# Two-layer graph network: gated message passing, then basis-decomposed relational convolution

A Trainium2 kernel in raw Bass, and a series of changes to it. Each change is traced through the code, then its result is given.

After the vector engine and ACT normalise `x` for `h_dram`, the vector and tensor engines order the 50000 edges twice, by source group and by destination group of 512 nodes, using one-hot matmuls that count, rank and place them into 392 columns of 128 slots. Each layer then runs 98 turns: the Pool engine gathers node rows into two buffers, the tensor engine transposes them and forms messages in `p_out`, ACT and the vector engine finish `msg`, and one-hot matmuls sum `msg` per node into `p_run`, which the vector engine adds to the table `T`. Between the layers, blocks of `T` are averaged, added to `x`, normalised and stored, and the self-loop product replaces the sums. The second layer's sums pass through a maximum with zero and are added to the stored `x1`. Explicit semaphores order all engines, and the vector engine waits on semaphores that it raises itself, chiefly `vdone`, between dependent instructions.

## The inputs

The reference program's inputs, by name, type and shape:

~~~text
x: float32 [50000, 64]
src: int32 [50000]
dst: int32 [50000]
edge_type_32: int32 [50000]
L0_gnn_W1: float32 [128, 64]
L0_gnn_b1: float32 [64]
L0_gnn_W2: float32 [64, 64]
L0_gnn_b2: float32 [64]
L0_gnn_Wg: float32 [64, 64]
L0_gnn_bg: float32 [64]
L1_gnn_coeff: float32 [32, 8]
L1_gnn_W: float32 [8, 64, 64]
L1_gnn_h_bias: float32 [64]
L1_gnn_loop_weight: float32 [64, 64]
~~~

## The kernel

This version passes the check below.

~~~python
from contextlib import ExitStack
import concourse.bass as bass
from concourse import mybir
ALU = mybir.AluOpType
ACT = mybir.ActivationFunctionType
AX = mybir.AxisListType
F32 = mybir.dt.float32
F16 = mybir.dt.float16
BF16 = mybir.dt.bfloat16
I32 = mybir.dt.int32
ds = bass.ds
N = 50000
E = 50000
D = 64
RELS, BASES = 32, 8
P = 128
R = 4
GN = P * R
NG = -(-N // GN)
LASTP = (N - (NG - 1) * GN) // R
EP, ET = 125, 400
TG = 4
SG = ET // TG
NT = NG * TG
ES = NT // TG
STEPS = ES + NG - 1
W = D + 1
EPS = 1e-5
NB = NG // 2
BT = 2 * R
assert EP * ET == E and NT * P >= E and ES == NG and NB * 2 == NG and (N - (NG - 1) * GN) % R == 0
def gnn_kernel(nc, x, src, dst, etype, w1, b1, w2, b2, wg, bg, coeff, wb, hbias, loopw, out):
    with ExitStack() as ctx:
        def sb(name, shape, dt=F32):
            return ctx.enter_context(nc.sbuf_tensor(name, shape, dt))
        def ps(name, dt=F32, cols=512):
            return ctx.enter_context(nc.psum_tensor(name, [P, cols], dt))
        def sem(name):
            return ctx.enter_context(nc.semaphore(name))
        h_dram = nc.dram_tensor("h_rows", [N, D], F32)
        h1_dram = nc.dram_tensor("h1_rows", [N, D], F32)
        x1_dram = nc.dram_tensor("x1_rows", [N, D], F32)
        T = sb("node_table", [P, NG, R, W])
        iota512 = sb("iota512", [P, GN])
        iota16 = sb("iota16", [P, NT], F16)
        iota_i = sb("iota_i", [P, GN], I32)
        rel3 = sb("rel3", [P, 3 * RELS], F16)
        group_base = sb("group_base", [P, NG])
        ident = sb("ident", [P, P])
        ident16 = sb("ident16", [P, P], F16)
        tri = sb("tri", [P, P], F16)
        trc = sb("trc", [P, P], F16)
        ones16 = sb("ones16", [P, P], F16)
        ones32 = sb("ones32", [P, P])
        zero16 = sb("zero16", [P, 512], F16)
        eps = sb("eps", [P, 1])
        e_src = sb("e_src", [EP, ET], I32)
        e_dst = sb("e_dst", [EP, ET], I32)
        e_typ = sb("e_typ", [EP, ET], I32)
        e_tmp = sb("e_tmp", [EP, ET], I32)
        e_tm2 = sb("e_tm2", [EP, ET], I32)
        e_tm3 = sb("e_tm3", [EP, ET], I32)
        part = [sb(f"part{c}", [EP, ET]) for c in range(4)]
        key = [sb(f"key{s}", [EP, ET]) for s in range(2)]
        pos_f = sb("pos_f", [EP, ET])
        place_hi = sb("place_hi", [EP, ET])
        place_lo = sb("place_lo", [EP, ET])
        key_hot = [sb(f"key_hot{b}", [EP, TG, NG], F16) for b in range(2)]
        junk = sb("junk", [EP, TG, NG])
        rank4 = sb("rank4", [EP, TG])
        totals = sb("totals", [P, NG])
        starts = sb("starts", [P, NG])
        hi_hot = [sb(f"hi_hot{b}", [EP, NT], F16) for b in range(2)]
        lo_hot = [sb(f"lo_hot{b}", [EP, 4, P], F16) for b in range(2)]
        dec = [sb(f"dec{c}", [P, NT]) for c in range(3)]
        dec_i = [sb(f"dec_i{c}", [P, NT], I32) for c in range(2)]
        node = [sb(f"segment_node{s}", [P, NT]) for s in range(2)]
        srt_src = [sb(f"sorted_src{s}", [P, NT + 2 * TG], I32) for s in range(2)]
        srt_dst = sb("sorted_dst", [P, NT + 2 * TG], I32)
        srt_typ = sb("sorted_typ", [P, NT])
        first_group = [sb(f"first_group{s}", [1, ES + 1], I32) for s in range(2)]
        idx = [sb(f"idx{b}", [P, 2, TG], I32) for b in range(2)]
        rows = [sb(f"rows{b}", [P, TG, 2, D]) for b in range(2)]
        rowsT = sb("rowsT", [P, TG * P])
        hidT = sb("hidT", [D + 1, TG * P])
        gate = sb("gate", [P, TG, D])
        msg = sb("msg", [P, TG, W])
        hot = [sb(f"hot{b}", [P, R, P]) for b in range(2)]
        rel_hot = sb("rel_hot", [P, TG, 3 * RELS], F16)
        rel_hotT = sb("rel_hotT", [3 * RELS, TG * P], BF16)
        scaled = [sb(f"scaled{c}", [P, TG * P]) for c in range(4)]
        xb = [sb(f"xb{b}", [P, BT, D]) for b in range(2)]
        hb = [sb(f"hb{b}", [P, BT, D]) for b in range(2)]
        x1b = [sb(f"x1b{b}", [P, BT, D]) for b in range(2)]
        cen = sb("cen", [P, BT, D])
        sq = sb("sq", [P, BT, D])
        hbT = sb("hbT", [P, 512])
        st = sb("st", [P, 6, BT])
        w1s = sb("w1s", [2 * D, D])
        b1s = sb("b1s", [D, 1])
        w2s = sb("w2s", [D + 1, 2 * D])
        w2T = sb("w2T", [D, D + 1])
        wgs = sb("wgs", [D, D])
        bgs = sb("bgs", [D + 1, D])
        c3 = sb("c3", [3 * RELS, BASES])
        c3r = sb("c3r", [3 * RELS, BASES])
        c3b = [sb(f"c3b{k}", [3 * RELS, BASES], BF16) for k in range(3)]
        cpart = sb("cpart", [3 * RELS, BASES], BF16)
        crep = sb("crep", [3 * RELS, BASES, D], BF16)
        wbs = sb("wbs", [P, 4, D])
        loop2 = sb("loop2", [P, P])
        hbias_s = sb("hbias_s", [P, D])
        pk = [ps(f"pk{i}") for i in range(4)]
        p_run = ps("p_run")
        p_tr = ps("p_tr")
        p_mm = ps("p_mm")
        p_out = ps("p_out")
        p_tr16 = p_mm[:, :].bitcast(F16)
        step_sum = p_run[:, 0:R * W].rearrange("p (r w) -> p r w", w=W)
        consts = sem("consts")
        loaded_edges = sem("loaded_edges")
        loaded_w = sem("loaded_w")
        vdone = sem("vector_done")
        wprep = sem("weights_prepared")
        w2_turned = sem("w2_turned")
        w2_copied = sem("w2_copied")
        w2_folded = sem("w2_folded")
        weights_ready = sem("weights_ready")
        key_ready = [sem(f"key_hot_ready{b}") for b in range(2)]
        key_used = [sem(f"key_hot_used{b}") for b in range(2)]
        starts_ready = sem("starts_ready")
        ranks_ready = sem("ranks_ready")
        ranks_read = sem("ranks_read")
        place_ready = [sem(f"place_hot_ready{b}") for b in range(2)]
        place_used = [sem(f"place_hot_used{b}") for b in range(2)]
        pieces_read = sem("pieces_read")
        x_loaded = [sem(f"x_loaded{b}") for b in range(2)]
        centred = sem("centred")
        squared = sem("squared")
        var_ready = sem("var_ready")
        dev_ready = sem("dev_ready")
        hb_ready = [sem(f"hb_ready{b}") for b in range(2)]
        hb_stored = [sem(f"hb_stored{b}") for b in range(2)]
        h1_turned = sem("h1_turned")
        h1_copied = sem("h1_copied")
        looped = sem("looped")
        loop_added = sem("loop_added")
        sorted_ready = sem("sorted_ready")
        idx_ready = [sem(f"idx_ready{b}") for b in range(2)]
        gathered = [sem(f"gathered{b}") for b in range(2)]
        gathers_started = sem("gathers_started")
        doubled = sem("rows_doubled")
        rows_turned = sem("rows_turned")
        turned_copied = sem("turned_copied")
        hid_ready = sem("hid_ready")
        hidT_ready = sem("hidT_ready")
        pre_ready = sem("pre_ready")
        gate_ready = sem("gate_ready")
        msg_ready = sem("msg_ready")
        rel_ready = sem("rel_ready")
        rel_turned = sem("rel_turned")
        relT_ready = sem("relT_ready")
        cof_ready = sem("cof_ready")
        scaled_ready = sem("scaled_ready")
        edge_out = sem("edge_out")
        hot_ready = [sem(f"hot_ready{b}") for b in range(2)]
        hot_used = [sem(f"hot_used{b}") for b in range(2)]
        step_added = sem("step_added")
        out_ready = [sem(f"out_ready{b}") for b in range(2)]
        out_stored = [sem(f"out_stored{b}") for b in range(2)]
        block = ctx.enter_context(nc.Block())
        def blocks(ap):
            full = ap[0:(NG - 2) * GN, :].rearrange("(g p r) f -> g p (r f)", p=P, r=R)
            return full
        def block_dma(eng, dram, tile, q, load, signal):
            t = tile[:, :, :].rearrange("p (g r) f -> p g (r f)", g=2)
            if q is not None:
                d = blocks(dram)[ds(q * 2, 2)].rearrange("g p x -> p g x")
                pairs = [(d, t)]
            else:
                lo = (NG - 2) * GN
                d0 = dram[lo:lo + GN, :].rearrange("(p r) f -> p (r f)", r=R)
                d1 = dram[lo + GN:N, :].rearrange("(p r) f -> p (r f)", r=R)
                pairs = [(d0, t[:, 0, :]), (d1, t[0:LASTP, 1, :])]
            for d, s in pairs:
                a, b = (s, d) if load else (d, s)
                eng.dma_start(a, b).then_inc(signal, 16)
        PAIRS = (NB - 1) // 2
        assert PAIRS * 2 + 1 == NB
        def over_blocks(eng, body):
            with eng.Fori(0, PAIRS) as i:
                for b in range(2):
                    body(i * 2 + b, b, i)
            body(None, 0, PAIRS)
        def moved(q, uses):
            return (uses + 1) * 16 if q is not None else uses * 16 + 32
        def moved_pass(b):
            return PAIRS * 16 + (0 if b else 32)
        class Chain:
            def __init__(self, eng, signal):
                self.eng, self.signal, self.base, self.n = eng, signal, 0, 0
            def __call__(self, ins):
                ins.then_inc(self.signal, 1)
                self.n += 1
                self.eng.wait_ge(self.signal, self.base + self.n)
            def loop(self, i, per):
                self.base, self.at, self.n = self.fixed + i * per, self.fixed, 0
            def enter(self):
                self.fixed = self.base + self.n
            def leave(self, turns, per):
                assert self.n == per, (self.n, per)
                self.base, self.n = self.fixed + turns * per, 0
        @block.sync
        def _(sp):
            for t, a in ((e_src, src), (e_dst, dst), (e_typ, etype)):
                sp.dma_start(t[:, :], a.rearrange("(p t) -> p t", p=EP)).then_inc(loaded_edges, 16)
            n = 0
            for t, a in ((w1s[:, :], w1), (b1s[:, :], b1.rearrange("(p o) -> p o", o=1)),
                         (w2s[0:D, 0:D], w2), (w2s[D:D + 1, 0:D], b2.rearrange("(o f) -> o f", o=1)),
                         (wgs[:, :], wg),
                         (c3[0:RELS, :], coeff), (c3[RELS:2 * RELS, :], coeff), (c3[2 * RELS:3 * RELS, :], coeff),
                         (wbs[:, :, :], wb.rearrange("b f o -> (b f) o").rearrange("(c p) o -> p c o", p=P)),
                         (hbias_s[:, :], hbias.rearrange("(o f) -> o f", o=1).broadcast_to([P, D]))):
                sp.dma_start(t, a).then_inc(loaded_w, 16)
                n += 16
            sp.wait_ge(wprep, 3)
            sp.dma_start(loop2[0:D, 0:D], loopw).then_inc(loaded_w, 16)
            sp.dma_start(loop2[D:P, D:P], loopw).then_inc(loaded_w, 16)
            sp.dma_start(bgs[D:D + 1, :], bg.rearrange("(o f) -> o f", o=1)).then_inc(loaded_w, 16)
            def load(dram, read, before):
                def body(q, b, uses):
                    sp.wait_ge(read[b], before * (PAIRS + 1 - b) + uses)
                    block_dma(sp, dram, xb[b], q, True, x_loaded[b])
                over_blocks(sp, body)
            load(x, hb_ready, 0)
            load(x, hb_ready, 1)
            for b in range(2):
                sp.wait_ge(hb_ready[b], 2 * (PAIRS + 1 - b))
                sp.wait_ge(hb_stored[b], 3 * moved_pass(b))
            load(x1_dram, out_ready, 0)
        @block.gpsimd
        def _(pool):
            pool.memset(iota_i[:, 0:1], 0).then_inc(consts, 1)
            nc.gpsimd.iota(iota512[:, :], [[1, R], [R, P]], base=0, channel_multiplier=0,
                           allow_small_or_imprecise_dtypes=True).then_inc(consts, 1)
            nc.gpsimd.iota(iota16[:, :], [[1, NT]], base=0, channel_multiplier=0,
                           allow_small_or_imprecise_dtypes=True).then_inc(consts, 1)
            nc.gpsimd.iota(rel3[:, :], [[0, 3], [1, RELS]], base=0, channel_multiplier=0,
                           allow_small_or_imprecise_dtypes=True).then_inc(consts, 1)
            nc.gpsimd.iota(group_base[:, :], [[GN, NG]], base=0, channel_multiplier=0,
                           allow_small_or_imprecise_dtypes=True).then_inc(consts, 1)
            nc.gpsimd.iota(ones32[:, :], [[1, P]], base=0, channel_multiplier=-1,
                           allow_small_or_imprecise_dtypes=True).then_inc(consts, 1)
            def store_h(q, b, uses):
                pool.wait_ge(hb_ready[b], uses + 1)
                block_dma(pool, h_dram, hb[b], q, False, hb_stored[b])
            over_blocks(pool, store_h)
            def gathers(layer, base, used, used_before):
                table = h_dram if layer == 0 else h1_dram
                per = 2 if layer == 0 else 1
                with pool.Fori(0, ES // 2) as i:
                    for b in range(2):
                        pool.wait_ge(idx_ready[b], base + i + 1)
                        pool.wait_ge(used, used_before + i * 2 + b)
                        pool.sem_inc(gathers_started, 1)
                        for u in range(TG):
                            for e in range(per):
                                pool.indirect_dma_start(
                                    out=rows[b][:, u, e, :], out_offset=None, in_=table[:, :],
                                    in_offset=bass.IndirectOffsetOnAxis(ap=idx[b][:, e, u:u + 1], axis=0)).then_inc(gathered[b], 16)
            for b in range(2):
                pool.wait_ge(hb_stored[b], moved_pass(b))
            pool.sem_inc(rows_turned, 1)
            gathers(0, 0, rows_turned, 0)
            def store_x1h1(q, b, uses):
                pool.wait_ge(hb_ready[b], (PAIRS + 1 - b) + uses + 1)
                block_dma(pool, x1_dram, x1b[b], q, False, hb_stored[b])
                block_dma(pool, h1_dram, hb[b], q, False, hb_stored[b])
            over_blocks(pool, store_x1h1)
            for b in range(2):
                pool.wait_ge(hb_stored[b], 3 * moved_pass(b))
            pool.wait_ge(rows_turned, ES + 1)
            gathers(1, ES // 2 + 1, rows_turned, ES)
            def store_out(q, b, uses):
                pool.wait_ge(out_ready[b], uses + 1)
                block_dma(pool, out, hb[b], q, False, out_stored[b])
            over_blocks(pool, store_out)
            for b in range(2):
                pool.wait_ge(out_stored[b], moved_pass(b))
        @block.scalar
        def _(act):
            act.wait_ge(w2_turned, 1)
            nc.scalar.activation(w2T[:, :], p_tr[0:D, 0:D + 1], ACT.Copy).then_inc(w2_copied, 1)
            act.wait_ge(wprep, 3)
            def norm(base):
                def body(q, b, uses):
                    c = base + (uses * 2 + b if q is not None else NB - 1)
                    act.wait_ge(centred, c + 1)
                    nc.scalar.activation(sq[:, :, :], cen[:, :, :], ACT.Square).then_inc(squared, 1)
                    act.wait_ge(var_ready, c + 1)
                    nc.scalar.activation(st[:, 3, :], st[:, 2, :], ACT.Sqrt, bias=eps[:, 0:1],
                                         scale=1.0 / D).then_inc(dev_ready, 1)
                    if base:
                        act.wait_ge(h1_turned, c - NB + 1)
                        nc.scalar.activation(hbT[:, :], p_tr[:, :], ACT.Copy).then_inc(h1_copied, 1)
                return body
            over_blocks(act, norm(0))
            with act.Fori(0, ES) as s:
                act.wait_ge(rows_turned, s + 2)
                nc.scalar.activation(rowsT[:, :], p_tr[:, :], ACT.Copy).then_inc(turned_copied, 1)
                act.wait_ge(hid_ready, s + 1)
                nc.scalar.activation(hidT[0:D, :], p_mm[0:D, :], ACT.Relu, bias=b1s[:, 0:1]).then_inc(hidT_ready, 1)
                act.wait_ge(pre_ready, s + 1)
                nc.scalar.activation(gate[:, :, :], p_out[:, :].rearrange("p (u e f) -> p u e f", u=TG, e=2)[:, :, 1, :],
                                     ACT.Sigmoid).then_inc(gate_ready, 1)
                act.wait_ge(msg_ready, s + 1)
            over_blocks(act, norm(NB))
            with act.Fori(0, ES // 2) as i:
                for b in range(2):
                    s = i * 2 + b
                    act.wait_ge(gathered[b], 16 * TG * (2 * (ES // 2) + i + 1))
                    nc.scalar.activation(rows[b][:, :, 1, :], rows[b][:, :, 0, :], ACT.Copy).then_inc(doubled, 1)
                    act.wait_ge(rel_turned, s + 1)
                    nc.scalar.activation(rel_hotT[:, :], p_tr16[0:3 * RELS, 0:TG * P], ACT.Copy).then_inc(relT_ready, 1)
                    act.wait_ge(rows_turned, ES + s + 2)
                    nc.scalar.activation(rowsT[:, :], p_tr[:, :], ACT.Copy).then_inc(turned_copied, 1)
                    act.wait_ge(edge_out, s + 1)
                    nc.scalar.activation(msg[:, :, 0:D],
                                         p_out[:, 0:TG * D].rearrange("p (u f) -> p u f", u=TG),
                                         ACT.Copy).then_inc(msg_ready, 1)
        @block.tensor
        def _(pe):
            mm = nc.tensor.matmul
            pe.wait_ge(loaded_w, 13 * 16)
            pe.wait_ge(wprep, 3)
            nc.tensor.transpose(p_tr[0:D, 0:D + 1], w2s[:, 0:D], ident[0:D + 1, 0:D + 1]).then_inc(w2_turned, 1)
            pe.wait_ge(w2_copied, 1)
            mm(p_mm[0:D + 1, 0:D], w2T[:, :], wgs[:, :], start=True, stop=True).then_inc(w2_folded, 1)
            def zero(bank, cols):
                return mm(bank[:, 0:cols], zero16[0:EP, 0:P], zero16[0:EP, 0:cols], start=True, stop=False,
                          skip_group_check=True)
            def add(out_, lhsT, rhs):
                return mm(out_, lhsT, rhs, start=False, stop=False, skip_group_check=True)
            def sort(s):
                zero(p_run, NG)
                with pe.Fori(0, SG // 2) as i:
                    for b in range(2):
                        pe.wait_ge(key_ready[b], 2 * s * (SG // 2) + i + 1)
                        for u in range(TG):
                            m = add(p_run[:, 0:NG], ones16[0:EP, :], key_hot[b][:, u, :])
                        m.then_inc(key_used[b], 1)
                pe.wait_ge(starts_ready, s + 1)
                for u in range(TG):
                    mm(p_run[:, u * NG:(u + 1) * NG], ones32[0:1, :], starts[0:1, :], start=(u == 0), stop=False,
                       skip_group_check=True)
                def slot(u):
                    return p_run[:, u * NG:(u + 1) * NG]
                with pe.Fori(0, SG // 2) as i:
                    for b in range(2):
                        pe.wait_ge(key_ready[b], (2 * s + 1) * (SG // 2) + i + 1)
                        m = add(p_run[:, 0:TG * NG], tri[0:EP, :], key_hot[b][:, :, :].rearrange("p u g -> p (u g)"))
                        for u in range(TG):
                            for v in range(u):
                                m = add(slot(u), ones16[0:EP, :], key_hot[b][:, v, :])
                        m.then_inc(ranks_ready, 1)
                        pe.wait_ge(ranks_read, s * SG + i * 2 + b + 1)
                        m = add(p_run[:, 0:TG * NG], trc[0:EP, :], key_hot[b][:, :, :].rearrange("p u g -> p (u g)"))
                        for u in range(TG):
                            for v in range(u + 1, TG):
                                m = add(slot(u), ones16[0:EP, :], key_hot[b][:, v, :])
                        m.then_inc(key_used[b], 1)
                if s:
                    pe.wait_ge(pieces_read, s)
                for c in range(3 + s):
                    zero(pk[c], NT)
                with pe.Fori(0, ET // 2) as i:
                    for b in range(2):
                        pe.wait_ge(place_ready[b], s * (ET // 2) + i + 1)
                        for c in range(3 + s):
                            m = add(pk[c][:, 0:NT], lo_hot[b][:, c, :], hi_hot[b][:, :])
                        m.then_inc(place_used[b], 1)
            sort(0)
            sort(1)
            pe.wait_ge(sorted_ready, 1)
            def steps(layer, s):
                g0 = pe.value_load(first_group[layer][0:1, ds(s, 1)], min_val=0, max_val=NG - 1)
                g1 = pe.value_load(first_group[layer][0:1, ds(s + 1, 1)], min_val=0, max_val=NG - 1)
                with pe.Fori(g0, g1 + 1) as g:
                    pe.wait_ge(msg_ready, layer * ES + s + 1)
                    k = s + g + layer * STEPS
                    pe.wait_ge(step_added, k)
                    for u in range(TG):
                        pe.wait_ge(hot_ready[u % 2], k * 2 + u // 2 + 1)
                        for r in range(R):
                            m = mm(step_sum[:, r, :], hot[u % 2][:, r, :], msg[:, u, :],
                                   start=(u == 0 and r == 0), stop=(u == TG - 1 and r == R - 1),
                                   skip_group_check=True)
                        m.then_inc(hot_used[u % 2], 1)
            pe.wait_ge(weights_ready, 1)
            with pe.Fori(0, ES // 2) as i:
                for b in range(2):
                    s = i * 2 + b
                    pe.wait_ge(gathered[b], 2 * 16 * TG * (i + 1))
                    pe.wait_ge(turned_copied, s)
                    for u in range(TG):
                        m = nc.tensor.transpose(p_tr[:, u * P:(u + 1) * P],
                                                rows[b][:, u, :, :].rearrange("p e f -> p (e f)"), ident[:, :])
                    m.then_inc(rows_turned, 1)
                    pe.wait_ge(turned_copied, s + 1)
                    mm(p_mm[0:D, :], w1s[:, :], rowsT[:, :], start=True, stop=True).then_inc(hid_ready, 1)
                    pe.wait_ge(hidT_ready, s + 1)
                    pe.wait_ge(msg_ready, s)
                    for u in range(TG):
                        m = mm(p_out[:, u * P:(u + 1) * P], hidT[:, u * P:(u + 1) * P], w2s[:, :],
                               start=(u == 0), stop=(u == TG - 1), skip_group_check=True)
                    m.then_inc(pre_ready, 1)
                    steps(0, s)
            def loop_block(q, b, uses):
                c = uses * 2 + b if q is not None else NB - 1
                pe.wait_ge(hb_ready[b], (PAIRS + 1 - b) + uses + 1)
                pe.wait_ge(h1_copied, c)
                for j in range(4):
                    m = nc.tensor.transpose(p_tr[:, j * P:(j + 1) * P],
                                            hb[b][:, 2 * j:2 * j + 2, :].rearrange("p t f -> p (t f)"), ident[:, :])
                m.then_inc(h1_turned, 1)
                pe.wait_ge(h1_copied, c + 1)
                pe.wait_ge(loop_added, c)
                for j in range(4):
                    m = mm(p_out[:, j * P:(j + 1) * P], hbT[:, j * P:(j + 1) * P], loop2[:, :],
                           start=(j == 0), stop=(j == 3), skip_group_check=True)
                m.then_inc(looped, 1)
            over_blocks(pe, loop_block)
            with pe.Fori(0, ES // 2) as i:
                for b in range(2):
                    s = i * 2 + b
                    pe.wait_ge(rel_ready, s + 1)
                    pe.wait_ge(relT_ready, s)
                    for u in range(TG):
                        m = nc.tensor.transpose(p_tr16[0:3 * RELS, u * P:(u + 1) * P], rel_hot[:, u, :], ident16[:, :])
                    m.then_inc(rel_turned, 1)
                    pe.wait_ge(doubled, s + 1)
                    pe.wait_ge(turned_copied, ES + s)
                    for u in range(TG):
                        m = nc.tensor.transpose(p_tr[:, u * P:(u + 1) * P],
                                                rows[b][:, u, :, :].rearrange("p e f -> p (e f)"), ident[:, :])
                    m.then_inc(rows_turned, 1)
                    pe.wait_ge(relT_ready, s + 1)
                    pe.wait_ge(scaled_ready, 4 * s)
                    for c in range(4):
                        mm(pk[c][:, :], crep[:, 2 * c:2 * c + 2, :].rearrange("p b f -> p (b f)"), rel_hotT[:, :],
                           start=True, stop=True).then_inc(cof_ready, 1)
                    pe.wait_ge(scaled_ready, 4 * s + 4)
                    pe.wait_ge(msg_ready, ES + s)
                    for u in range(TG):
                        for c in range(4):
                            m = mm(p_out[:, u * D:(u + 1) * D], scaled[c][:, u * P:(u + 1) * P], wbs[:, c, :],
                                   start=(u == 0 and c == 0), stop=(u == TG - 1 and c == 3), skip_group_check=True)
                    m.then_inc(edge_out, 1)
                    steps(1, s)
        @block.vector
        def _(dve):
            v = nc.vector
            done = Chain(dve, vdone)
            dve.wait_ge(consts, 6)
            v.tensor_scalar(tri[:, :], ones32[:, :], 0.0, None, ALU.is_gt).then_inc(vdone, 1)
            v.tensor_scalar(trc[:, :], ones32[:, :], 0.0, None, ALU.is_le).then_inc(vdone, 1)
            v.tensor_scalar(ident[:, :], ones32[:, :], 0.0, None, ALU.is_equal).then_inc(vdone, 1)
            v.tensor_scalar(ident16[:, :], ones32[:, :], 0.0, None, ALU.is_equal).then_inc(vdone, 1)
            dve.wait_ge(vdone, 4)
            done.n = 4
            done(v.memset(ones32[:, :], 1.0))
            v.memset(ones16[:, :], 1.0)
            v.memset(zero16[:, :], 0.0)
            v.memset(T[:, :, :, :], 0.0)
            v.memset(hidT[D:D + 1, :], 1.0)
            v.memset(msg[:, :, D:W], 1.0)
            for b in range(2):
                v.memset(xb[b][:, :, :], 0.0)
            for t in (srt_src[0], srt_src[1], srt_dst):
                v.memset(t[:, NT:NT + 2 * TG], 0)
            v.memset(loop2[:, :], 0.0).then_inc(wprep, 1)
            v.memset(bgs[:, :], 0.0).then_inc(wprep, 1)
            v.memset(eps[:, :], EPS).then_inc(wprep, 1)
            dve.wait_ge(loaded_w, 13 * 16)
            dve.wait_ge(w2_folded, 1)
            v.tensor_tensor(w2s[:, D:2 * D], p_mm[0:D + 1, 0:D], bgs[:, :], ALU.add).then_inc(weights_ready, 1)
            done(v.tensor_copy(c3b[0][:, :], c3[:, :]))
            done(v.tensor_tensor(c3r[:, :], c3[:, :], c3b[0][:, :], ALU.subtract))
            done(v.tensor_copy(c3b[1][:, :], c3r[:, :]))
            done(v.tensor_tensor(c3[:, :], c3r[:, :], c3b[1][:, :], ALU.subtract))
            done(v.tensor_copy(c3b[2][:, :], c3[:, :]))
            for k in range(3):
                done(v.tensor_copy(cpart[k * RELS:(k + 1) * RELS, :], c3b[k][k * RELS:(k + 1) * RELS, :]))
            done(v.tensor_copy(crep[:, :, :], cpart[:, :].rearrange("p (b o) -> p b o", o=1).broadcast_to([3 * RELS, BASES, D])))
            dve.wait_ge(loaded_edges, 48)
            done(v.tensor_scalar(e_tmp[:, :], e_src[:, :], 5, None, ALU.arith_shift_right))
            done(v.tensor_copy(part[0][:, :], e_tmp[:, :]))
            done(v.tensor_scalar(e_tmp[:, :], e_src[:, :], 31, 5, ALU.bitwise_and, ALU.logical_shift_left))
            done(v.tensor_scalar(e_tm2[:, :], e_dst[:, :], 11, None, ALU.arith_shift_right))
            done(v.tensor_tensor(e_tm3[:, :], e_tmp[:, :], e_tm2[:, :], ALU.bitwise_or))
            done(v.tensor_copy(part[1][:, :], e_tm3[:, :]))
            done(v.tensor_scalar(e_tmp[:, :], e_dst[:, :], 2047, None, ALU.bitwise_and))
            done(v.tensor_scalar(part[2][:, :], e_tmp[:, :], 1.0, None, ALU.add))
            done(v.tensor_copy(part[3][:, :], e_typ[:, :]))
            for k, e in enumerate((e_src, e_dst)):
                done(v.tensor_scalar(e_tmp[:, :], e[:, :], 9, None, ALU.arith_shift_right))
                done(v.tensor_copy(key[k][:, :], e_tmp[:, :]))
            def norm(X, H, c):
                done(v.tensor_reduce(st[:, 0, :], X, AX.X, ALU.add))
                done(v.tensor_scalar(st[:, 1, :], st[:, 0, :], 1.0 / D, None, ALU.mult))
                v.tensor_tensor(cen[:, :, :], X, st[:, 1, :].rearrange("p (t o) -> p t o", o=1).broadcast_to([P, BT, D]),
                                ALU.subtract).then_inc(centred, 1)
                dve.wait_ge(squared, c + 1)
                v.tensor_reduce(st[:, 2, :], sq[:, :, :], AX.X, ALU.add).then_inc(var_ready, 1)
                dve.wait_ge(dev_ready, c + 1)
                done(v.reciprocal(st[:, 4, :], st[:, 3, :]))
                return v.scalar_tensor_tensor(
                    out=H, in0=cen[:, :, :], scalar=0.0,
                    in1=st[:, 4, :].rearrange("p (t o) -> p t o", o=1).broadcast_to([P, BT, D]),
                    op0=ALU.max, op1=ALU.mult)
            def chained(body, per):
                done.enter()
                with dve.Fori(0, PAIRS) as i:
                    for b in range(2):
                        done.loop(i * 2 + b, per)
                        body(i * 2 + b, b, i)
                done.leave(2 * PAIRS, per)
                body(None, 0, PAIRS)
            def first(q, b, uses):
                c = uses * 2 + b if q is not None else NB - 1
                dve.wait_ge(x_loaded[b], moved(q, uses))
                dve.wait_ge(hb_stored[b], uses * 16)
                norm(xb[b][:, :, :], hb[b][:, :, :], c).then_inc(hb_ready[b], 1)
            chained(first, 3)
            def sort(s):
                def hots(b, i, base):
                    dve.wait_ge(key_used[b], base + i)
                    for u in range(TG):
                        t = i * (2 * TG) + b * TG + u
                        m = v.tensor_scalar(key_hot[b][:, u, :], iota16[0:EP, 0:NG], key[s][:, ds(t, 1)], None,
                                            ALU.is_equal)
                    m.then_inc(key_ready[b], 1)
                with dve.Fori(0, SG // 2) as i:
                    for b in range(2):
                        hots(b, i, 2 * s * (SG // 2))
                for b in range(2):
                    dve.wait_ge(key_used[b], (2 * s + 1) * (SG // 2))
                done(v.tensor_copy(totals[:, :], p_run[:, 0:NG]))
                done(v.tensor_tensor_scan(starts[:, :], ones32[:, 0:NG], totals[:, :], 0.0, ALU.mult, ALU.add))
                v.tensor_tensor(starts[:, :], starts[:, :], totals[:, :], ALU.subtract).then_inc(starts_ready, 1)
                dve.wait_ge(starts_ready, s + 1)
                done.enter()
                with dve.Fori(0, SG // 2) as i:
                    for b in range(2):
                        done.loop(i * 2 + b, 1)
                        hots(b, i, (2 * s + 1) * (SG // 2))
                        dve.wait_ge(key_ready[b], (2 * s + 1) * (SG // 2) + i + 1)
                        dve.wait_ge(ranks_ready, s * SG + i * 2 + b + 1)
                        for u in range(TG):
                            m = v.tensor_tensor_reduce(junk[:, u, :], p_run[0:EP, u * NG:(u + 1) * NG], key_hot[b][:, u, :],
                                                       1.0, 0.0, ALU.mult, ALU.add, rank4[:, u:u + 1])
                        m.then_inc(ranks_read, 1)
                        dve.wait_ge(ranks_read, s * SG + i * 2 + b + 1)
                        done(v.tensor_copy(pos_f[:, ds(i * (2 * TG) + b * TG, TG)], rank4[:, :]))
                done.leave(SG, 1)
                done(v.tensor_copy(e_tmp[:, :], pos_f[:, :]))
                done(v.tensor_scalar(e_tm2[:, :], e_tmp[:, :], 7, None, ALU.arith_shift_right))
                done(v.tensor_scalar(e_tm3[:, :], e_tmp[:, :], P - 1, None, ALU.bitwise_and))
                done(v.tensor_copy(place_hi[:, :], e_tm2[:, :]))
                done(v.tensor_copy(place_lo[:, :], e_tm3[:, :]))
                with dve.Fori(0, ET // 2) as i:
                    for b in range(2):
                        dve.wait_ge(place_used[b], s * (ET // 2) + i)
                        t = i * 2 + b
                        v.tensor_scalar(hi_hot[b][:, :], iota16[0:EP, :], place_hi[:, ds(t, 1)], None, ALU.is_equal)
                        for c in range(3 + s):
                            m = v.tensor_scalar(lo_hot[b][:, c, :], iota16[0:EP, 0:P], place_lo[:, ds(t, 1)],
                                                part[c][:, ds(t, 1)], ALU.is_equal, ALU.mult)
                        m.then_inc(place_ready[b], 1)
                for b in range(2):
                    dve.wait_ge(place_used[b], (s + 1) * (ET // 2))
                done(v.tensor_copy(dec_i[0][:, :], pk[1][:, 0:NT]))
                done(v.tensor_scalar(dec_i[1][:, :], dec_i[0][:, :], 5, None, ALU.arith_shift_right))
                done(v.tensor_copy(dec[0][:, :], dec_i[1][:, :]))
                done(v.scalar_tensor_tensor(out=dec[1][:, :], in0=pk[0][:, 0:NT], scalar=32.0, in1=dec[0][:, :],
                                            op0=ALU.mult, op1=ALU.add))
                done(v.tensor_copy(srt_src[s][:, 0:NT], dec[1][:, :]))
                done(v.tensor_scalar(dec_i[1][:, :], dec_i[0][:, :], 31, None, ALU.bitwise_and))
                done(v.tensor_copy(dec[0][:, :], dec_i[1][:, :]))
                done(v.tensor_scalar(dec[2][:, :], pk[2][:, 0:NT], -1.0, 0.0, ALU.add, ALU.max))
                done(v.scalar_tensor_tensor(out=dec[2][:, :], in0=dec[0][:, :], scalar=2048.0, in1=dec[2][:, :],
                                            op0=ALU.mult, op1=ALU.add))
                if s == 0:
                    done(v.tensor_copy(srt_dst[:, 0:NT], dec[2][:, :]))
                else:
                    done(v.tensor_copy(srt_typ[:, :], pk[3][:, 0:NT]))
                seg = dec[1] if s == 0 else dec[2]
                done(v.tensor_copy(dec_i[0][0:1, :], seg[0:1, :]))
                done(v.tensor_scalar(dec_i[1][0:1, :], dec_i[0][0:1, :], 9, None, ALU.arith_shift_right))
                done(v.tensor_copy(first_group[s][0:1, 0:ES],
                                   dec_i[1][0:1, :].rearrange("p (s u) -> p s u", u=TG)[:, :, 0]))
                done(v.memset(first_group[s][0:1, 0:1], 0))
                done(v.memset(first_group[s][0:1, ES:ES + 1], NG - 1))
                done(v.tensor_scalar(dec[0][:, :], pk[2][:, 0:NT], 0.0, -65536.0, ALU.is_equal, ALU.mult))
                v.tensor_tensor(node[s][:, :], seg[:, :], dec[0][:, :], ALU.add).then_inc(pieces_read, 1)
                dve.wait_ge(pieces_read, s + 1)
            sort(0)
            sort(1)
            v.memset(junk[:, 0, 0:1], 0.0).then_inc(sorted_ready, 1)
            def steps(layer, s):
                g0 = dve.value_load(first_group[layer][0:1, ds(s, 1)], min_val=0, max_val=NG - 1)
                g1 = dve.value_load(first_group[layer][0:1, ds(s + 1, 1)], min_val=0, max_val=NG - 1)
                with dve.Fori(g0, g1 + 1) as g:
                    k = s + g + layer * STEPS
                    for u in range(TG):
                        dve.wait_ge(hot_used[u % 2], k * 2 + u // 2)
                        v.tensor_scalar(hot[u % 2][:, :, :].rearrange("p r n -> p (r n)"), iota512[:, :],
                                        group_base[:, ds(g, 1)], node[layer][:, ds(s * TG + u, 1)],
                                        ALU.add, ALU.is_equal).then_inc(hot_ready[u % 2], 1)
                    dve.wait_ge(hot_used[1], k * 2 + 2)
                    dve.wait_ge(step_added, k)
                    tg = T[:, ds(g, 1), :, :].rearrange("p g r w -> p (g r w)")
                    v.tensor_tensor(tg, tg, p_run[:, 0:R * W], ALU.add).then_inc(step_added, 1)
            def put_idx(layer, b, i):
                at = ds(i * (2 * TG) + b * TG, TG)
                m = v.tensor_copy(idx[b][:, 0, :], srt_src[layer][:, at])
                if layer == 0:
                    m = v.tensor_copy(idx[b][:, 1, :], srt_dst[:, at])
                m.then_inc(idx_ready[b], 1)
            for b in range(2):
                put_idx(0, b, 0)
            with dve.Fori(0, ES // 2) as i:
                for b in range(2):
                    s = i * 2 + b
                    dve.wait_ge(gate_ready, s + 1)
                    v.tensor_tensor(msg[:, :, 0:D], p_out[:, :].rearrange("p (u e f) -> p u e f", u=TG, e=2)[:, :, 0, :],
                                    gate[:, :, :], ALU.mult).then_inc(msg_ready, 1)
                    dve.wait_ge(gathered[b], 2 * 16 * TG * (i + 1))
                    put_idx(0, b, i + 1)
                    steps(0, s)
            def second(q, b, uses):
                c = uses * 2 + b if q is not None else NB - 1
                Tb = (T[:, ds(q * 2, 2), :, :] if q is not None else T[:, NG - 2:NG, :, :]).rearrange("p g r w -> p (g r) w")
                dve.wait_ge(x_loaded[b], moved(q, uses) + moved_pass(b))
                dve.wait_ge(hb_stored[b], uses * 32 + moved_pass(b))
                done(v.tensor_scalar(st[:, 0, :], Tb[:, :, D:W].rearrange("p t w -> p (t w)"), 1.0, None, ALU.max))
                done(v.reciprocal(st[:, 1, :], st[:, 0, :]))
                done(v.tensor_tensor(cen[:, :, :], Tb[:, :, 0:D],
                                     st[:, 1, :].rearrange("p (t o) -> p t o", o=1).broadcast_to([P, BT, D]), ALU.mult))
                done(v.tensor_tensor(x1b[b][:, :, :], xb[b][:, :, :], cen[:, :, :], ALU.add))
                norm(x1b[b][:, :, :], hb[b][:, :, :], NB + c).then_inc(hb_ready[b], 1)
                dve.wait_ge(looped, c + 1)
                v.tensor_tensor(Tb[:, :, 0:D], p_out[:, :].rearrange("p (t f) -> p t f", f=D),
                                hbias_s[:, :].rearrange("p (o f) -> p o f", o=1).broadcast_to([P, BT, D]),
                                ALU.add).then_inc(loop_added, 1)
            dve.wait_ge(step_added, STEPS)
            chained(second, 7)
            dve.wait_ge(loop_added, NB)
            for b in range(2):
                dve.wait_ge(gathered[b], 2 * 16 * TG * (ES // 2))
            for b in range(2):
                put_idx(1, b, 0)
            with dve.Fori(0, ES // 2) as i:
                for b in range(2):
                    s = i * 2 + b
                    dve.wait_ge(rel_turned, s)
                    for u in range(TG):
                        m = v.tensor_scalar(rel_hot[:, u, :], rel3[:, :], srt_typ[:, ds(s * TG + u, 1)], None,
                                            ALU.is_equal)
                    m.then_inc(rel_ready, 1)
                    dve.wait_ge(gathered[b], 16 * TG * (2 * (ES // 2) + i + 1))
                    put_idx(1, b, i + 1)
                    dve.wait_ge(turned_copied, ES + s + 1)
                    dve.wait_ge(edge_out, s)
                    for c in range(4):
                        dve.wait_ge(cof_ready, 4 * s + c + 1)
                        v.tensor_tensor(scaled[c][:, :], pk[c][:, :], rowsT[:, :], ALU.mult).then_inc(scaled_ready, 1)
                    steps(1, s)
            dve.wait_ge(step_added, 2 * STEPS)
            def third(q, b, uses):
                Tb = (T[:, ds(q * 2, 2), :, :] if q is not None else T[:, NG - 2:NG, :, :]).rearrange("p g r w -> p (g r) w")
                dve.wait_ge(x_loaded[b], moved(q, uses) + 2 * moved_pass(b))
                dve.wait_ge(out_stored[b], uses * 16)
                v.scalar_tensor_tensor(out=hb[b][:, :, :], in0=Tb[:, :, 0:D], scalar=0.0, in1=xb[b][:, :, :],
                                       op0=ALU.max, op1=ALU.add).then_inc(out_ready[b], 1)
            over_blocks(dve, third)
_INS = ['x', 'src', 'dst', 'edge_type_32', 'L0_gnn_W1', 'L0_gnn_b1', 'L0_gnn_W2', 'L0_gnn_b2', 'L0_gnn_Wg', 'L0_gnn_bg',
        'L1_gnn_coeff', 'L1_gnn_W', 'L1_gnn_h_bias', 'L1_gnn_loop_weight']
def kernel(**inputs):
    import numpy as _np
    import concourse.bacc as _bacc
    from concourse import mybir as _mybir
    from concourse.bass_utils import run_bass_kernel_spmd as _run
    nc = _bacc.Bacc("TRN2", target_bir_lowering=False, num_devices=1)
    arrays, args = {}, []
    for name in _INS:
        a = _np.ascontiguousarray(inputs[name])
        arrays[f"in_{name}"] = a
        args.append(nc.dram_tensor(f"in_{name}", a.shape, _mybir.dt.from_np(a.dtype), kind="ExternalInput").ap())
    args.append(nc.dram_tensor("out_0", (N, D), F32, kind="ExternalOutput").ap())
    gnn_kernel(nc, *args)
    r = _run(nc, [arrays], core_ids=[0])
    return r.results[0]["out_0"]
~~~

## The check

Each version is built for the chip and then run in the instruction-level simulator with its race detector on. The run must end, and the outputs must be finite and agree with the reference within bounds. A version can fail by a data race (a PSUM bank conflict among them), a semaphore race, a deadlock, NaN or inf, wrong values, a read of memory that it has not written, or a refusal by the build. The simulator fills memory that was never written with NaN and refuses most reads of bytes that still belong to an earlier tile.

## Change 1, to the kernel above

~~~diff
--- before.py
+++ after.py
@@ -385,8 +385,8 @@
             def steps(layer, s):
                 g0 = pe.value_load(first_group[layer][0:1, ds(s, 1)], min_val=0, max_val=NG - 1)
                 g1 = pe.value_load(first_group[layer][0:1, ds(s + 1, 1)], min_val=0, max_val=NG - 1)
+                pe.wait_ge(msg_ready, layer * ES + s + 1)
                 with pe.Fori(g0, g1 + 1) as g:
-                    pe.wait_ge(msg_ready, layer * ES + s + 1)
                     k = s + g + layer * STEPS
                     pe.wait_ge(step_added, k)
                     for u in range(TG):
~~~

In the tensor engine's `steps`, the wait on `msg_ready` moves from inside the `Fori` over `g` to just before it. Two things are to be checked: whether one wait for `layer * ES + s + 1` covers the reads of `msg` in every turn of the loop, and whether `msg` stays unwritten for the next `s` until the last turn's matmuls have read it.

The threshold `layer * ES + s + 1` contains neither `g` nor `k`. `msg_ready` rises once per `s`: to 98 from the vector engine's products in the first layer, then to 196 from ACT's copies in the second, and nothing lowers it. The wait stands ahead of the `Fori`, so the matmuls of every turn issue behind the write for that `s`. That writer waits for `gate_ready` or `edge_out`, whose chains need nothing that the tensor engine issues after this wait, so the wait can be met.

In the first layer the vector engine reaches its next write of `msg` after its own `steps(0, s)`, where each turn has `dve.wait_ge(hot_used[1], k * 2 + 2)`. The tensor engine raises `hot_used[1]` twice a turn, at `u = 1` and `u = 3`, so this count marks the turn's last matmul. The Trainium skill's TensorE page states that matmuls complete in program order, so all reads are over.

In the second layer ACT writes `msg` after `act.wait_ge(edge_out, s + 1)`. The matmul carrying that increment is issued after every earlier `steps`, so it completes after their reads.

Verdict: it passes the check.

Result: the version passed the check.

## Change 2, to the kernel above

~~~diff
--- before.py
+++ after.py
@@ -196,20 +196,18 @@
             return (uses + 1) * 16 if q is not None else uses * 16 + 32
         def moved_pass(b):
             return PAIRS * 16 + (0 if b else 32)
-        class Chain:
-            def __init__(self, eng, signal):
-                self.eng, self.signal, self.base, self.n = eng, signal, 0, 0
-            def __call__(self, ins):
-                ins.then_inc(self.signal, 1)
-                self.n += 1
-                self.eng.wait_ge(self.signal, self.base + self.n)
-            def loop(self, i, per):
-                self.base, self.at, self.n = self.fixed + i * per, self.fixed, 0
-            def enter(self):
-                self.fixed = self.base + self.n
-            def leave(self, turns, per):
-                assert self.n == per, (self.n, per)
-                self.base, self.n = self.fixed + turns * per, 0
+        own = [0, 0, 0]
+        def done(ins):
+            ins.then_inc(vdone, 1)
+            own[1] += 1
+            nc.vector.wait_ge(vdone, own[0] + own[1])
+        def loop_starts():
+            own[2] = own[0] + own[1]
+        def turn(i, per):
+            own[0], own[1] = own[2] + i * per, 0
+        def loop_ends(turns, per):
+            assert own[1] == per, (own[1], per)
+            own[0], own[1] = own[2] + turns * per, 0
         @block.sync
         def _(sp):
             for t, a in ((e_src, src), (e_dst, dst), (e_typ, etype)):
@@ -267,7 +265,8 @@
                             for e in range(per):
                                 pool.indirect_dma_start(
                                     out=rows[b][:, u, e, :], out_offset=None, in_=table[:, :],
-                                    in_offset=bass.IndirectOffsetOnAxis(ap=idx[b][:, e, u:u + 1], axis=0)).then_inc(gathered[b], 16)
+                                    in_offset=bass.IndirectOffsetOnAxis(ap=idx[b][:, e, u:u + 1], axis=0),
+                                    bounds_check=N - 1, oob_is_err=True).then_inc(gathered[b], 16)
             for b in range(2):
                 pool.wait_ge(hb_stored[b], moved_pass(b))
             pool.sem_inc(rows_turned, 1)
@@ -460,14 +459,13 @@
         @block.vector
         def _(dve):
             v = nc.vector
-            done = Chain(dve, vdone)
             dve.wait_ge(consts, 6)
             v.tensor_scalar(tri[:, :], ones32[:, :], 0.0, None, ALU.is_gt).then_inc(vdone, 1)
             v.tensor_scalar(trc[:, :], ones32[:, :], 0.0, None, ALU.is_le).then_inc(vdone, 1)
             v.tensor_scalar(ident[:, :], ones32[:, :], 0.0, None, ALU.is_equal).then_inc(vdone, 1)
             v.tensor_scalar(ident16[:, :], ones32[:, :], 0.0, None, ALU.is_equal).then_inc(vdone, 1)
             dve.wait_ge(vdone, 4)
-            done.n = 4
+            own[1] = 4
             done(v.memset(ones32[:, :], 1.0))
             v.memset(ones16[:, :], 1.0)
             v.memset(zero16[:, :], 0.0)
@@ -483,6 +481,7 @@
             v.memset(eps[:, :], EPS).then_inc(wprep, 1)
             dve.wait_ge(loaded_w, 13 * 16)
             dve.wait_ge(w2_folded, 1)
+            v.tensor_scalar(w2s[:, 0:D], w2s[:, 0:D], 0.5, None, ALU.mult)
             v.tensor_tensor(w2s[:, D:2 * D], p_mm[0:D + 1, 0:D], bgs[:, :], ALU.add).then_inc(weights_ready, 1)
             done(v.tensor_copy(c3b[0][:, :], c3[:, :]))
             done(v.tensor_tensor(c3r[:, :], c3[:, :], c3b[0][:, :], ALU.subtract))
@@ -519,12 +518,12 @@
                     in1=st[:, 4, :].rearrange("p (t o) -> p t o", o=1).broadcast_to([P, BT, D]),
                     op0=ALU.max, op1=ALU.mult)
             def chained(body, per):
-                done.enter()
+                loop_starts()
                 with dve.Fori(0, PAIRS) as i:
                     for b in range(2):
-                        done.loop(i * 2 + b, per)
+                        turn(i * 2 + b, per)
                         body(i * 2 + b, b, i)
-                done.leave(2 * PAIRS, per)
+                loop_ends(2 * PAIRS, per)
                 body(None, 0, PAIRS)
             def first(q, b, uses):
                 c = uses * 2 + b if q is not None else NB - 1
@@ -549,10 +548,10 @@
                 done(v.tensor_tensor_scan(starts[:, :], ones32[:, 0:NG], totals[:, :], 0.0, ALU.mult, ALU.add))
                 v.tensor_tensor(starts[:, :], starts[:, :], totals[:, :], ALU.subtract).then_inc(starts_ready, 1)
                 dve.wait_ge(starts_ready, s + 1)
-                done.enter()
+                loop_starts()
                 with dve.Fori(0, SG // 2) as i:
                     for b in range(2):
-                        done.loop(i * 2 + b, 1)
+                        turn(i * 2 + b, 1)
                         hots(b, i, (2 * s + 1) * (SG // 2))
                         dve.wait_ge(key_ready[b], (2 * s + 1) * (SG // 2) + i + 1)
                         dve.wait_ge(ranks_ready, s * SG + i * 2 + b + 1)
@@ -562,7 +561,7 @@
                         m.then_inc(ranks_read, 1)
                         dve.wait_ge(ranks_read, s * SG + i * 2 + b + 1)
                         done(v.tensor_copy(pos_f[:, ds(i * (2 * TG) + b * TG, TG)], rank4[:, :]))
-                done.leave(SG, 1)
+                loop_ends(SG, 1)
                 done(v.tensor_copy(e_tmp[:, :], pos_f[:, :]))
                 done(v.tensor_scalar(e_tm2[:, :], e_tmp[:, :], 7, None, ALU.arith_shift_right))
                 done(v.tensor_scalar(e_tm3[:, :], e_tmp[:, :], P - 1, None, ALU.bitwise_and))
@@ -633,8 +632,9 @@
                 for b in range(2):
                     s = i * 2 + b
                     dve.wait_ge(gate_ready, s + 1)
-                    v.tensor_tensor(msg[:, :, 0:D], p_out[:, :].rearrange("p (u e f) -> p u e f", u=TG, e=2)[:, :, 0, :],
-                                    gate[:, :, :], ALU.mult).then_inc(msg_ready, 1)
+                    v.scalar_tensor_tensor(out=msg[:, :, 0:D], in0=gate[:, :, :], scalar=1.0,
+                                           in1=p_out[:, :].rearrange("p (u e f) -> p u e f", u=TG, e=2)[:, :, 0, :],
+                                           op0=ALU.add, op1=ALU.mult).then_inc(msg_ready, 1)
                     dve.wait_ge(gathered[b], 2 * 16 * TG * (i + 1))
                     put_idx(0, b, i + 1)
                     steps(0, s)
~~~

The change replaces `Chain` with functions over `own`, bounds-checks the gathers, halves `w2s[:, 0:D]`, and multiplies by `gate` plus one when forming `msg`. Two things are to be checked: whether the thresholds that `done` waits for on `vdone` equal the increments made by then, and whether the function ACT writes into `gate` makes the halved product equal the sigmoid-gated message.

`done` adds one to `vdone` and to `own[1]`, then waits for `own[0] + own[1]`. Before the first block loop the increments number 4 + 1 + 9 + 13 = 27, saved in `own[2]`. Turn t starts from 27 + 3t and `first` makes three increments, and `loop_ends(48, 3)` moves the base to 171. The rank loops make 1 per turn and `second` makes 7, each asserted. So each threshold equals the increments made. The gather bound is also met: indices are node ids up to 49999, or 0 in empty slots.

`w2s[:, 0:D]` is halved behind `w2_folded`, after the gate columns were derived from the full weights. With m the ungated message and z the gate input, the `e = 0` half of `p_out` holds m/2 and the `e = 1` half holds z. ACT still writes `ACT.Sigmoid` of z into `gate`.

The new instruction forms (sigmoid(z) + 1)·m/2 where sigmoid(z)·m is due. The excess is (1 − sigmoid(z))·m/2: at z = 0 the message is 0.75m for 0.5m. These sums enter `T`, then `x1b`, which `third` adds into the output, so the values are wrong.

Verdict: it gives wrong values.

Result: the version gave wrong values.

~~~text
output 0 (50000, 64): relative error 1.031e-01 (under 2e-2 is asked for); farthest at (0, 30): 5.360645294189453 for 0.43915432691574097
~~~

## Change 3, to the kernel above

~~~diff
--- before.py
+++ after.py
@@ -483,6 +483,7 @@
             v.memset(eps[:, :], EPS).then_inc(wprep, 1)
             dve.wait_ge(loaded_w, 13 * 16)
             dve.wait_ge(w2_folded, 1)
+            v.tensor_scalar(w2s[:, 0:D], w2s[:, 0:D], 0.5, None, ALU.mult)
             v.tensor_tensor(w2s[:, D:2 * D], p_mm[0:D + 1, 0:D], bgs[:, :], ALU.add).then_inc(weights_ready, 1)
             done(v.tensor_copy(c3b[0][:, :], c3[:, :]))
             done(v.tensor_tensor(c3r[:, :], c3[:, :], c3b[0][:, :], ALU.subtract))
~~~

The change adds a vector instruction that multiplies `w2s[:, 0:D]` by 0.5 in place before the folded half of `w2s` is written. Two things are to be checked: whether the in-place write is ordered after the transpose that reads `w2s` and before the matmuls released by `weights_ready`, and whether the values that reach `msg` in the first layer agree with the reference under this factor.

The transpose reading `w2s[:, 0:D]` raises `w2_turned`; ACT's copy to `w2T` raises `w2_copied`; the fold matmul then raises `w2_folded`. The added instruction stands behind `dve.wait_ge(w2_folded, 1)`, so the transpose has finished. The following `tensor_tensor` writes only `w2s[:, D:2 * D]` and raises `weights_ready` from the same FIFO queue, and the tensor engine waits for that before its layer loop. The in-place write is ordered on both sides.

The gate columns come from the full weights in `p_mm` plus `bgs`, so `gate` is still sigmoid(z) of the full z. The other 64 columns of `w2s`, including the bias row `D`, are halved, so the `e = 0` part of `p_out` is m/2. The `tensor_tensor` into `msg[:, :, 0:D]` multiplies it by `gate` with no factor of 2, giving half of sigmoid(z)·m.

Column `D` of `msg` stays 1.0, so the edge counts in `T` are unchanged, and `second` computes half of each mean. That enters `x1b`, `h1_dram` and, through `third`, the output, whose values are therefore wrong.

Verdict: it gives wrong values.

Result: the version gave wrong values.

~~~text
output 0 (50000, 64): relative error 1.109e-01 (under 2e-2 is asked for); farthest at (0, 62): 4.904690265655518 for 10.651236534118652
~~~
